# A change to a kernel

A Trainium2 kernel in Tile for eight cores. Each change is traced through the code before it is run; then its result is given, and at the end why.

## The inputs

From the reference program:

~~~python
kernel_name = 'mk_sandwich_d1_jaxref_r8_5bbef2'
~~~

The reference program's inputs, by name, type and shape, before any split over the cores:

~~~text
L0_attn_hidden_states: bfloat16 [1, 1024, 512]
L0_attn_in_proj_w: bfloat16 [18560, 512]
L0_attn_conv_w: bfloat16 [10240, 1, 4]
L0_attn_conv_b: bfloat16 [10240]
L0_attn_dt_bias: bfloat16 [128]
L0_attn_A_log: bfloat16 [128]
L0_attn_D: bfloat16 [128]
L0_attn_norm_weight: bfloat16 [8192]
L0_attn_out_proj_w: bfloat16 [512, 8192]
L0_ffn_W_gate: bfloat16 [1376, 512]
L0_ffn_W_up: bfloat16 [1376, 512]
L0_ffn_W_down: bfloat16 [512, 1376]
~~~

## The kernel

This version passes the check below. Lines that stand in the diff are not repeated here, as marked.

~~~python
from concourse import mybir
# ... lines 2 to 10 stand in the diff
ACT = mybir.ActivationFunctionType
ALU = mybir.AluOpType
RG = [list(range(8))]
ALL = ("core_a", "core_b", "hbm")
L, HID, INTER, FF = 1024, 512, 8192, 1376
NCH = 8
EPS = 1e-5
def input_shard_spec():
    return {
        "L0_attn_out_proj_w": (None, ALL),
        "L0_attn_norm_weight": (ALL,),
    }
def kernel(tc, ins, outs):
    nc = tc.nc
    V, S, G, PE, SP = nc.vector, nc.scalar, nc.gpsimd, nc.tensor, nc.sync
    x = ins["L0_attn_hidden_states"][0]
    W = ins["L0_attn_in_proj_w"]
    cw_d = ins["L0_attn_conv_w"]
    cb_d = ins["L0_attn_conv_b"]
    Wo = ins["L0_attn_out_proj_w"]
    nw_d = ins["L0_attn_norm_weight"]
    Wg, Wu, Wd = ins["L0_ffn_W_gate"], ins["L0_ffn_W_up"], ins["L0_ffn_W_down"]
# ... lines 33 to 303 stand in the diff
        for a in range(4):
# ... lines 305 to 319 stand in the diff
            pu = pmm.tile([128, 4, 128], F32, name="mm")
            for wT, pp in ((wgT, pg), (wuT, pu)):
                for i in range(n):
                    f = f0 + i
# ... lines 324 to 330 stand in the diff
                V.tensor_tensor(hT[0:m, f0 + a : f0 + b, :], hg[0:m, a:b, :], pu[0:m, a:b, :], ALU.mult)
        fp = pop.tile([128, HID], F32, name="op")
        for f in range(11):
# ... lines 334 to 340 stand in the diff
        ov = outs[0][0].rearrange("(c s i) d -> s c i d", c=8, s=8)
        for s in range(8):
            (SP, S)[s % 2].dma_start(out=ov[s], in_=every[:, s, :])
~~~

## The check

Each version is built for the chip and then run in the instruction-level simulator with its race detector on. The run must end, and the outputs must be finite and agree with the reference within bounds. A version can fail by a data race, a semaphore race, a deadlock, NaN or inf, wrong values, a read of memory that it has not written, or a refusal by the build. The simulator fills memory that was never written with NaN and refuses most reads of bytes that still belong to an earlier tile. Tile gives a tile its slot at its first write; tiles of one tag take their slots in the order in which the code first writes them, while other ready work may be reordered; a deadlock over slots is found when the kernel is built.

## Change 1, to the kernel above

~~~diff
--- before.py
+++ after.py
@@ -2,9 +2,8 @@
 import concourse.bass as bass
 from concourse.masks import make_identity
 from concourse.kernels.custom_comms.mesh import (
-    tile_mesh_alltoall_device,
-    tile_mesh_reducescatter_device,
     tile_mesh_allgather_device,
+    tile_mesh_einops_device,
 )
 F32 = mybir.dt.float32
 BF = mybir.dt.bfloat16
@@ -33,271 +32,452 @@
     with (
         tc.sbuf_pool(name="cst", bufs=1) as cst,
         tc.sbuf_pool(name="wrk", bufs=2) as wrk,
-        tc.sbuf_pool(name="rp", bufs=3) as rp,
-        tc.psum_pool(name="pmm", bufs=2) as pmm,
-        tc.psum_pool(name="pex", bufs=2) as pex,
-        tc.psum_pool(name="py", bufs=1) as py,
-        tc.psum_pool(name="pst", bufs=1) as pst,
+        tc.sbuf_pool(name="w1", bufs=1) as w1,
+        tc.sbuf_pool(name="w3", bufs=3) as w3,
+        tc.psum_pool(name="pmm", bufs=3) as pmm,
+        tc.psum_pool(name="ppa", bufs=2) as ppa,
         tc.psum_pool(name="ptp", bufs=1) as ptp,
         tc.psum_pool(name="pop", bufs=1) as pop,
+        tc.psum_pool(name="pmi", bufs=1) as pmi,
         tc.tile_pool(name="dr", bufs=1, space=bass.MemoryType.DRAM) as dr,
+        tc.manual_schedule(),
     ):
+        xs = cst.tile([128, NCH, HID], BF, name="xs")
+        xv = x.rearrange("(c p) d -> p c d", p=128)
+        ldx = lambda c: SP.dma_start(out=xs[:, c : c + 2, :], in_=xv[:, c : c + 2, :])
+        ldx(0), ldx(2)
         pid_s = SP.partition_id()
         pid_a = S.partition_id()
-        pid_g = G.partition_id()
-        xs = cst.tile([128, NCH, HID], BF, name="xs")
-        xv = x.rearrange("(c p) d -> p c d", p=128)
-        for c in range(0, NCH, 2):
-            SP.dma_start(out=xs[:, c : c + 2, :], in_=xv[:, c : c + 2, :])
         hsW = dr.tile([1024, HID], BF, name="hsW")
         gtW = dr.tile([1024, HID], BF, name="gtW")
         hsv = W[INTER : 2 * INTER, :].rearrange("(j r p) d -> r j p d", r=8, p=64)
         gtv = W[0:INTER, :].rearrange("(j r p) d -> r j p d", r=8, p=64)
-        for i in range(4):
-            S.dma_start(
-                out=hsW[i * 256 : (i + 1) * 256, :].rearrange("(a j p) d -> a j p d", a=1, p=64),
-                in_=hsv[bass.ds(pid_a, 1), 4 * i : 4 * i + 4],
+        def gather(eng, pid, dst, src, i, n):
+            eng.dma_start(
+                out=dst[i * n * 64 : (i + 1) * n * 64, :].rearrange("(a j p) d -> a j p d", a=1, p=64),
+                in_=src[bass.ds(pid, 1), n * i : n * i + n],
             )
-        for i in range(2):
-            S.dma_start(
-                out=gtW[i * 512 : (i + 1) * 512, :].rearrange("(a j p) d -> a j p d", a=1, p=64),
-                in_=gtv[bass.ds(pid_a, 1), 8 * i : 8 * i + 8],
-            )
-        cw = cst.tile([128, 10, 4], BF, name="cw")
-        cb = cst.tile([128, 10], BF, name="cb")
-        dcol = cst.tile([128, 8], BF, name="dcol")
-        cwv = cw_d[0:INTER].rearrange("(q hh r p) o k -> r hh p q (o k)", hh=2, r=8, p=64)
-        cbv = cb_d[0:INTER].rearrange("(q hh r p) -> r hh p q", hh=2, r=8, p=64)
-        dv = ins["L0_attn_D"].rearrange("(q hh r) -> r hh q", hh=2, r=8)
-        for hh in range(2):
-            sl = slice(64 * hh, 64 * hh + 64)
-            G.dma_start(out=cw[sl, 0:8, :], in_=cwv[bass.ds(pid_g, 1), hh].rearrange("a p q k -> (a p) q k"))
-            G.dma_start(out=cb[sl, 0:8], in_=cbv[bass.ds(pid_g, 1), hh].rearrange("a p q -> (a p) q"))
-            G.dma_start(out=dcol[sl, :], in_=dv[bass.ds(pid_g, 1), hh].broadcast_to([64, 8]))
-        for i in range(2):
-            base = INTER + 1024 * i
-            G.dma_start(out=cw[:, 8 + i, :], in_=cw_d[bass.ds(base + pid_g * 128, 128)].rearrange("p o k -> p (o k)"))
-            G.dma_start(out=cb[:, 8 + i : 9 + i], in_=cb_d[bass.ds(base + pid_g * 128, 128)].rearrange("(p o) -> p o", o=1))
-        dtb = cst.tile([128, 16], BF, name="dtb")
-        alog = cst.tile([128, 16], BF, name="alog")
-        for t, nm in ((dtb, "L0_attn_dt_bias"), (alog, "L0_attn_A_log")):
-            v = ins[nm].rearrange("(j r) -> r j", r=8)
-            G.dma_start(out=t[:], in_=v[bass.ds(pid_g, 1)].broadcast_to([128, 16]))
-        nwT = cst.tile([128, 8], BF, name="nwT")
-        nwv = nw_d.rearrange("(hh q p) -> hh p q", hh=2, p=64)
-        for hh in range(2):
-            G.dma_start(out=nwT[64 * hh : 64 * hh + 64, :], in_=nwv[hh])
+        ident = cst.tile([128, 128], BF, name="ident")
+        make_identity(nc, ident[:])
+        pid_g = G.partition_id()
+        gather(S, pid_a, hsW, hsv, 0, 4)
+        gather(S, pid_a, hsW, hsv, 1, 4)
         whs = cst.tile([128, 4, 1024], BF, name="whs")
         wgt = cst.tile([128, 4, 1024], BF, name="wgt")
         wB = cst.tile([128, 4, 128], BF, name="wB")
         wC = cst.tile([128, 4, 128], BF, name="wC")
         wdt = cst.tile([128, 4, 16], BF, name="wdt")
         dtv = W[2 * INTER + 2048 :, :].rearrange("(j r) d -> r j d", r=8)
-        SP.dma_start_transpose(wdt[:], dtv[bass.ds(pid_s, 1)].rearrange("a j d -> (a j) d"))
+        def tr_hs(i):
+            SP.dma_start_transpose(whs[:, :, i * 256 : (i + 1) * 256], hsW[i * 256 : (i + 1) * 256, :])
+        def tr_gt(i):
+            SP.dma_start_transpose(wgt[:, :, i * 512 : (i + 1) * 512], gtW[i * 512 : (i + 1) * 512, :])
         SP.dma_start_transpose(wB[:], W[bass.ds(2 * INTER + pid_s * 128, 128), :])
         SP.dma_start_transpose(wC[:], W[bass.ds(2 * INTER + 1024 + pid_s * 128, 128), :])
-        for i in range(4):
-            SP.dma_start_transpose(whs[:, :, i * 256 : (i + 1) * 256], hsW[i * 256 : (i + 1) * 256, :])
-        for i in range(2):
-            SP.dma_start_transpose(wgt[:, :, i * 512 : (i + 1) * 512], gtW[i * 512 : (i + 1) * 512, :])
-        woN = cst.tile([128, 8, HID], BF, name="woN", tag="xs")
-        SP.dma_start_transpose(woN[:], Wo[:, :])
-        wgT = cst.tile([128, 4, FF], BF, name="wgT")
-        wuT = cst.tile([128, 4, FF], BF, name="wuT")
-        wdT = cst.tile([128, 11, HID], BF, name="wdT")
-        SP.dma_start_transpose(wgT[:], Wg[:, :])
-        SP.dma_start_transpose(wuT[:], Wu[:, :])
-        SP.dma_start_transpose(wdT[:, 0:10, :], Wd[:, 0:1280])
-        wdl = cst.tile([128, 4, 96], BF, name="wdl")
-        S.dma_start(out=wdl[:], in_=Wd[:, 1280:FF].rearrange("(a p) f -> p a f", p=128))
-        woT = cst.tile([128, 8, HID], BF, name="woT")
+        ldx(4), ldx(6)
+        SP.dma_start_transpose(wdt[:], dtv[bass.ds(pid_s, 1)].rearrange("a j d -> (a j) d"))
+        gather(SP, pid_s, hsW, hsv, 2, 4)
+        gather(SP, pid_s, hsW, hsv, 3, 4)
+        tr_hs(0), tr_hs(1)
+        gather(SP, pid_s, gtW, gtv, 0, 8)
+        gather(SP, pid_s, gtW, gtv, 1, 8)
+        tr_hs(2), tr_hs(3), tr_gt(0), tr_gt(1)
+        cw = cst.tile([128, 10, 4], BF, name="cw")
+        cb = cst.tile([128, 10], BF, name="cb")
+        dcol = cst.tile([128, 8], BF, name="dcol")
+        dtb = cst.tile([128, 16], BF, name="dtb")
+        alog = cst.tile([128, 16], BF, name="alog")
+        nwT = cst.tile([128, 8], BF, name="nwT")
+        cwv = cw_d[0:INTER].rearrange("(q hh r p) o k -> r hh p q (o k)", hh=2, r=8, p=64)
+        cbv = cb_d[0:INTER].rearrange("(q hh r p) -> r hh p q", hh=2, r=8, p=64)
+        dv = ins["L0_attn_D"].rearrange("(q hh r) -> r hh q", hh=2, r=8)
+        nwv = nw_d.rearrange("(hh q p) -> hh p q", hh=2, p=64)
+        bcw = cw_d[INTER:].rearrange("(i r p) o k -> r p i (o k)", i=2, r=8)
+        bcb = cb_d[INTER:].rearrange("(i r p) -> r p i", i=2, r=8)
+        G.dma_start(out=cw[:, 8:10, :], in_=bcw[bass.ds(pid_g, 1)].rearrange("a p i k -> (a p) i k"))
+        for t, nm in ((dtb, "L0_attn_dt_bias"), (alog, "L0_attn_A_log")):
+            v = ins[nm].rearrange("(j r) -> r j", r=8)
+            G.dma_start(out=t[:], in_=v[bass.ds(pid_g, 1)].broadcast_to([128, 16]))
         for hh in range(2):
-            for q in range(2):
-                S.dma_start(
-                    out=woT[64 * hh : 64 * hh + 64].rearrange("p (i q) d -> p q i d", q=2)[:, q],
-                    in_=woN[64 * q : 64 * q + 64, 4 * hh : 4 * hh + 4, :],
-                )
-        xo = cst.tile([128, HID], BF, name="xo")
-        xov = x.rearrange("(c s i) d -> s c i d", c=8, s=8)
-        S.dma_start(out=xo[:], in_=xov[bass.ds(pid_a, 1)].rearrange("a c i d -> (a c) i d"))
-        ident = cst.tile([128, 128], BF, name="ident")
-        make_identity(nc, ident[:])
+            sl = slice(64 * hh, 64 * hh + 64)
+            G.dma_start(out=cw[sl, 0:8, :], in_=cwv[bass.ds(pid_g, 1), hh].rearrange("a p q k -> (a p) q k"))
+        G.dma_start(out=cb[:, 8:10], in_=bcb[bass.ds(pid_g, 1)].rearrange("a p i -> (a p) i"))
+        for hh in range(2):
+            sl = slice(64 * hh, 64 * hh + 64)
+            G.dma_start(out=cb[sl, 0:8], in_=cbv[bass.ds(pid_g, 1), hh].rearrange("a p q -> (a p) q"))
         tri = cst.tile([128, 128], BF, name="tri")
         G.memset(tri[:], 1.0)
         G.affine_select(out=tri[:], in_=tri[:], compare_op=ALU.is_ge, fill=0.0, base=0, pattern=[[1, 128]], channel_multiplier=-1)
         upp = cst.tile([128, 128], BF, name="upp")
         G.memset(upp[:], 1.0)
         G.affine_select(out=upp[:], in_=upp[:], compare_op=ALU.is_gt, fill=0.0, base=0, pattern=[[-1, 128]], channel_multiplier=1)
-        ones = cst.tile([128, 128], BF, name="ones")
-        V.memset(ones[:], 1.0)
         diag = cst.tile([128, 10, 4, 128], BF, name="diag")
-        for q in (8, 9, 0, 1, 2, 3, 4, 5, 6, 7):
+        def mk_diag(q):
             G.tensor_tensor(
                 diag[:, q], ident[:, None, :].broadcast_to([128, 4, 128]),
                 cw[:, q, :, None].broadcast_to([128, 4, 128]), ALU.mult)
+        for q in (8, 9, 0, 1, 2):
+            mk_diag(q)
+        for hh in range(2):
+            sl = slice(64 * hh, 64 * hh + 64)
+            G.dma_start(out=dcol[sl, :], in_=dv[bass.ds(pid_g, 1), hh].broadcast_to([64, 8]))
+            G.dma_start(out=nwT[sl, :], in_=nwv[hh])
+        for q in (3, 4, 5, 6, 7):
+            mk_diag(q)
+        ones = cst.tile([128, 128], BF, name="ones")
+        V.memset(ones[:], 1.0)
+        mhalf = cst.tile([128, 1], F32, name="mhalf")
+        V.memset(mhalf[:], -0.5)
+        epst = cst.tile([128, 1], F32, name="epst")
+        V.memset(epst[:], EPS)
+        mi = pmi.tile([128, 4, 128], F32, name="mi")
+        xnT = cst.tile([128, 4, L], BF, name="xnT")
+        mvx = cst.tile([128, NCH, 2], F32, name="mvx")
+        rsx = cst.tile([128, NCH], F32, name="rsx")
+        def ln_stats(c):
+            for i in (c, c + 1):
+                st = wrk.tile([128, 6], F32, name="st_x")
+                V.bn_stats(st[:], xs[:, i, :])
+                V.bn_aggr(mvx[:, i, :], st[:])
+            S.activation(out=rsx[:, c : c + 2], in_=mvx[:, c : c + 2, 1], func=ACT.Sqrt, bias=epst[:])
+        def ln_norm(c):
+            V.reciprocal(rsx[:, c : c + 2], rsx[:, c : c + 2])
+            for i in (c, c + 1):
+                xn = wrk.tile([128, HID], BF, name="xn")
+                V.tensor_scalar(xn[:], xs[:, i, :], mvx[:, i, 0:1], rsx[:, i : i + 1], ALU.subtract, ALU.mult)
+                tp = pmm.tile([128, 4, 128], BF, name="xt", tag="mm")
+                for k in range(4):
+                    PE.transpose(tp[:, k, :], xn[:, k * 128 : (k + 1) * 128], ident[:])
+                S.activation(out=xnT[:, :, i * 128 : (i + 1) * 128], in_=tp[:], func=ACT.Copy)
+        dtx = cst.tile([128, NCH, 16], F32, name="dtx")
+        dta = cst.tile([128, NCH, 16], F32, name="dta")
+        ea = cst.tile([128, 16], F32, name="ea")
+        dt = cst.tile([128, NCH, 16], F32, name="dt")
+        av = cst.tile([128, NCH, 16], BF, name="av")
+        dec = cst.tile([128, 2, NCH, 16], F32, name="dec")
+        ddt = cst.tile([128, NCH, 16], F32, name="ddt")
+        fT = cst.tile([16, NCH, 128], BF, name="fT")
+        fD = dr.tile([16, NCH, 128], BF, name="fD")
+        def dt_part1():
+            dtp = mi[:, 0].rearrange("p (c j) -> p c j", c=NCH)
+            for c in range(NCH):
+                for k in range(4):
+                    PE.matmul(dtp[:, c, :], lhsT=xnT[:, k, c * 128 : (c + 1) * 128], rhs=wdt[:, k, :], start=(k == 0), stop=(k == 3))
+            V.tensor_tensor(dtx[:], dtp, dtb[:, None, :].broadcast_to([128, NCH, 16]), ALU.add)
+            S.activation(out=ea[:], in_=alog[:], func=ACT.Exp)
+            S.activation(out=dta[:], in_=dtx[:], func=ACT.Abs)
+            S.activation(out=dta[:], in_=dta[:], func=ACT.Exp, scale=-1.0)
+            S.activation(out=dta[:], in_=dta[:], func=ACT.Ln, bias=1.0)
+        def dt_part2():
+            V.scalar_tensor_tensor(dt[:], dtx[:], 0.0, dta[:], ALU.max, ALU.add)
+            V.scalar_tensor_tensor(av[:], dt[:], -1.0, ea[:, None, :].broadcast_to([128, NCH, 16]), ALU.mult, ALU.mult)
+        def dt_part3():
+            dep = ppa.tile([128, 2, NCH, 16], F32, name="pa")
+            PE.matmul(dep[:, 0], lhsT=upp[:], rhs=av[:], start=True, stop=True)
+            PE.matmul(dep[:, 1], lhsT=ones[:], rhs=av[:], start=True, stop=True)
+            S.activation(out=dec[:], in_=dep[:], func=ACT.Exp)
+            for i in range(2):
+                fp_ = ppa.tile([16, 4, 128], F32, name="pa")
+                for j in range(4):
+                    PE.matmul(fp_[:, j, :], lhsT=av[:, 4 * i + j, :], rhs=tri[:], start=True, stop=True)
+                S.activation(out=fT[:, 4 * i : 4 * i + 4, :], in_=fp_[:], func=ACT.Exp)
+            V.tensor_tensor(ddt[:], dt[:], dec[:, 0], ALU.mult)
+            SP.dma_start(out=fD[:], in_=fT[:])
+        hsT = cst.tile([128, 10, L], BF, name="hsT")
+        sg = cst.tile([128, 8, L], BF, name="sg")
+        halo = cst.tile([128, 10, 3], BF, name="halo")
+        raws = {}
+        def proj(hf, q):
+            ts = slice(hf * 512, hf * 512 + 512)
+            raw = raws[hf, q] = w3.tile([128, 3 + 512], BF, name="raw")
+            wsrc = wB[:] if q == 8 else wC[:] if q == 9 else whs[:, :, q * 128 : (q + 1) * 128]
+            ps = pmm.tile([128, 512], F32, name="mm")
+            for k in range(4):
+                PE.matmul(ps[:], lhsT=wsrc[:, k, :], rhs=xnT[:, k, ts], start=(k == 0), stop=(k == 3))
+            if hf == 0:
+                V.memset(raw[:, 0:3], 0.0)
+            else:
+                V.tensor_copy(raw[:, 0:3], halo[:, q, :])
+            V.tensor_copy(raw[:, 3:515], ps[:])
+            if hf == 0:
+                V.tensor_copy(halo[:, q, :], raw[:, 512:515])
+        def conv(hf, q):
+            ts = slice(hf * 512, hf * 512 + 512)
+            raw = raws[hf, q]
+            ps2 = ppa.tile([128, 512], F32, name="pa")
+            for k in range(4):
+                PE.matmul(ps2[:], lhsT=diag[:, q, k, :], rhs=raw[:, k : k + 512], start=(k == 0), stop=(k == 3))
+            S.activation(out=hsT[:, q, ts], in_=ps2[:], func=ACT.Silu, bias=cb[:, q : q + 1])
+        def gate(hf, q):
+            ts = slice(hf * 512, hf * 512 + 512)
+            ps = pmm.tile([128, 512], F32, name="mm")
+            for k in range(4):
+                PE.matmul(ps[:], lhsT=wgt[:, k, q * 128 : (q + 1) * 128], rhs=xnT[:, k, ts], start=(k == 0), stop=(k == 3))
+            S.activation(out=sg[:, q, ts], in_=ps[:], func=ACT.Silu)
+        yo = cst.tile([128, HID], BF, name="yo")
+        st_ = [dict() for _ in range(NCH)]
+        def mk_r(c):
+            d = st_[c]
+            d["r"] = wrk.tile([128, 16, 128], BF, name="r")
+            G.tensor_tensor(
+                d["r"][:], tri[:, None, :].broadcast_to([128, 16, 128]),
+                av[:, c, :, None].broadcast_to([128, 16, 128]), ALU.mult)
+        def mk_exp(c):
+            d = st_[c]
+            todo = [("dtE", dt[:, c])]
+            if c < NCH - 1:
+                todo.append(("ddE", ddt[:, c]))
+            if 0 < c < NCH - 1:
+                todo.append(("cdE", dec[:, 1, c]))
+            for nm, src in todo:
+                d[nm] = wrk.tile([128, 16, 64], BF, name=nm)
+                G.tensor_copy(d[nm][:], src[:, :, None].broadcast_to([128, 16, 64]))
+        def ld_F(c):
+            st_[c]["Fb"] = wrk.tile([128, 16, 128], BF, name="Fb")
+            SP.dma_start(out=st_[c]["Fb"][:], in_=fD[None, :, c, :].broadcast_to([128, 16, 128]))
+        def mk_E(c, lo=0, hi=4):
+            d = st_[c]
+            if lo == 0:
+                d["E"] = w3.tile([128, 16, 128], BF, name="E")
+            for i in range(lo, hi):
+                pa = ppa.tile([128, 4, 128], F32, name="pa")
+                PE.matmul(pa[:], lhsT=upp[:], rhs=d["r"][:, 4 * i : 4 * i + 4, :], start=True, stop=True)
+                S.activation(out=d["E"][:, 4 * i : 4 * i + 4, :], in_=pa[:], func=ACT.Exp)
+        def tsl(c):
+            return slice(c * 128, c * 128 + 128)
+        def a_pe(c):
+            d = st_[c]
+            ts = tsl(c)
+            PE.matmul(mi[:, 0], lhsT=hsT[:, 8, ts], rhs=hsT[:, 9, ts], start=True, stop=True)
+            tp = ptp.tile([128, 8, 128], BF, name="tp")
+            for q in range(8):
+                PE.transpose(tp[:, q, :], hsT[:, q, ts], ident[:])
+            d["hk"] = w1.tile([128, 16, 64], BF, name="hk")
+            S.activation(out=d["hk"][:], in_=tp[:].rearrange("p q (hh e) -> p (q hh) e", hh=2), func=ACT.Copy)
+            if c < NCH - 1:
+                PE.matmul(mi[:, 1], lhsT=hsT[:, 8, ts], rhs=ident[:], start=True, stop=True)
+        def a_v1(c):
+            d = st_[c]
+            ts = tsl(c)
+            gm = wrk.tile([128, 128], BF, name="gm")
+            V.tensor_tensor(gm[:], mi[:, 0], tri[:], ALU.mult)
+            if c < NCH - 1:
+                d["Bk"] = wrk.tile([128, 128], BF, name="Bk")
+                V.tensor_copy(d["Bk"][:], mi[:, 1])
+            E = d["E"]
+            V.tensor_tensor(E[:], E[:], gm[:, None, :].broadcast_to([128, 16, 128]), ALU.mult)
+        def a_v2(c):
+            d = st_[c]
+            if c < NCH - 1:
+                d["Xd"] = w1.tile([128, 16, 64], BF, name="Xd")
+                V.tensor_tensor(d["Xd"][:], d["hk"][:], d["ddE"][:], ALU.mult)
+            d["X"] = wrk.tile([128, 16, 64], BF, name="X")
+            V.tensor_tensor(d["X"][:], d["hk"][:], d["dtE"][:], ALU.mult)
+        def a_v3(c):
+            d = st_[c]
+            if c > 0:
+                V.tensor_tensor(d["Fb"][:], d["Fb"][:], hsT[:, 9, None, tsl(c)].broadcast_to([128, 16, 128]), ALU.mult)
+        def s_v(c):
+            if 0 < c < NCH - 1:
+                st_[c]["Sd"] = w1.tile([128, 16, 64], BF, name="Sd")
+                V.tensor_tensor(st_[c]["Sd"][:], st_[c - 1]["S"][:], st_[c]["cdE"][:], ALU.mult)
+        def s_pe(c):
+            if c == NCH - 1:
+                return
+            d = st_[c]
+            d["S"] = wrk.tile([128, 16, 64], BF, name="Sbf")
+            for i in range(2):
+                ps = ppa.tile([128, 8, 64], F32, name="st", tag="pa")
+                PE.matmul(ps[:], lhsT=d["Bk"][:], rhs=d["Xd"][:, 8 * i : 8 * i + 8, :], start=True, stop=(c == 0))
+                if c > 0:
+                    PE.matmul(ps[:], lhsT=ident[:], rhs=d["Sd"][:, 8 * i : 8 * i + 8, :], start=False, stop=True)
+                S.activation(out=d["S"][:, 8 * i : 8 * i + 8, :], in_=ps[:], func=ACT.Copy)
+        def y_pe(c, i):
+            d = st_[c]
+            ts = tsl(c)
+            X, M = d["X"], d["E"]
+            if i == 0:
+                d["xg"] = wrk.tile([128, 8, 128], BF, name="xg")
+            yp = pmm.tile([128, 4, 128], F32, name="yp", tag="mm")
+            for qq in range(4):
+                q = 4 * i + qq
+                hv = [(2 * q + hh, slice(64 * hh, 64 * hh + 64)) for hh in range(2)]
+                for h, sl in hv:
+                    PE.matmul(yp[sl, qq, :], lhsT=ddiag[:, q, sl], rhs=hsT[:, q, ts], start=True, stop=False)
+                if c > 0:
+                    for h, sl in hv:
+                        PE.matmul(yp[sl, qq, :], lhsT=st_[c - 1]["S"][:, h, :], rhs=d["Fb"][:, h, :], start=False, stop=False)
+                for h, sl in hv:
+                    PE.matmul(yp[sl, qq, :], lhsT=X[:, h, :], rhs=M[:, h, :], start=False, stop=True)
+            V.tensor_tensor(d["xg"][:, 4 * i : 4 * i + 4, :], yp[:], sg[:, 4 * i : 4 * i + 4, ts], ALU.mult)
+        def a2a(c):
+            d = st_[c]
+            d["xr"] = wrk.tile([128, 8, 128], BF, name="xr")
+            tile_mesh_einops_device(tc, d["xr"][:], d["xg"][:], rearrange="R P S F -> S P R F", replica_groups=RG, stream="a2a")
+        def o_sq(c):
+            sq = st_[c]["sq"] = w1.tile([128, 8, 128], BF, name="sq")
+            V.tensor_tensor(sq[:], st_[c]["xr"][:], st_[c]["xr"][:], ALU.mult)
+        def o_pe(c):
+            d = st_[c]
+            xr, sq = d["xr"], d["sq"]
+            ssp = mi[:, 2, 0:1]
+            for R in range(8):
+                PE.matmul(ssp, lhsT=sq[:, R, :], rhs=ones[:, 0:1], start=(R == 0), stop=(R == 7))
+            op = pop.tile([128, HID], F32, name="op")
+            for R in range(8):
+                PE.matmul(op[:], lhsT=xr[:, R, :], rhs=woT[:, R, :], start=(R == 0), stop=(R == 7))
+            d["ssp"], d["op"] = ssp, op
+        def o_rr(c):
+            d = st_[c]
+            d["rr"] = wrk.tile([128, 1], F32, name="rr")
+            V.tensor_scalar(d["rr"][:], d["ssp"], 1.0 / 1024, EPS, ALU.mult, ALU.add)
+            G.tensor_tensor(d["rr"][:], d["rr"][:], mhalf[:], ALU.pow)
+        def o_rs(c):
+            d = st_[c]
+            yc = wrk.tile([128, HID], BF, name="yc")
+            S.activation(out=yc[:], in_=d["op"][:], func=ACT.Copy, scale=d["rr"][:])
+            tile_mesh_einops_device(tc, yo[16 * c : 16 * c + 16, :], yc[:], reduce="R (S p) f -> S p f", op=ALU.add, replica_groups=RG, stream="rs")
+        ln_stats(0), ln_stats(2)
+        ln_norm(0), ln_norm(2)
+        proj(0, 8)
+        ln_stats(4), ln_stats(6)
+        proj(0, 9)
+        ln_norm(4)
+        conv(0, 8)
+        ln_norm(6)
+        dt_part1()
+        proj(0, 0)
+        conv(0, 9)
+        proj(0, 1)
+        dt_part2()
+        mk_r(0)
+        conv(0, 0)
+        proj(0, 2)
+        mk_r(1)
+        conv(0, 1)
+        proj(0, 3)
+        conv(0, 2)
+        dt_part3()
+        woN = cst.tile([128, 8, HID], BF, name="woN", tag="xs")
+        SP.dma_start_transpose(woN[:], Wo[:, :])
+        ld_F(1)
+        wgT = cst.tile([128, 4, FF], BF, name="wgT")
+        wuT = cst.tile([128, 4, FF], BF, name="wuT")
+        wdT = cst.tile([128, 11, HID], BF, name="wdT")
+        SP.dma_start_transpose(wgT[:], Wg[:, :])
+        woT = cst.tile([128, 8, HID], BF, name="woT")
+        for hh in range(2):
+            for q in range(2):
+                SP.dma_start(
+                    out=woT[64 * hh : 64 * hh + 64].rearrange("p (i q) d -> p q i d", q=2)[:, q],
+                    in_=woN[64 * q : 64 * q + 64, 4 * hh : 4 * hh + 4, :],
+                )
+        SP.dma_start_transpose(wuT[:], Wu[:, :])
+        SP.dma_start_transpose(wdT[:, 0:10, :], Wd[:, 0:1280])
+        wdl = cst.tile([128, 4, 96], BF, name="wdl")
+        SP.dma_start(out=wdl[:], in_=Wd[:, 1280:FF].rearrange("(a p) f -> p a f", p=128))
+        xo = cst.tile([128, HID], BF, name="xo")
+        xov = x.rearrange("(c s i) d -> s c i d", c=8, s=8)
+        SP.dma_start(out=xo[:], in_=xov[bass.ds(pid_s, 1)].rearrange("a c i d -> (a c) i d"))
+        ld_F(2)
+        mk_exp(0)
+        mk_E(0)
+        proj(0, 4)
         ddiag = cst.tile([128, 8, 128], BF, name="ddiag")
         G.tensor_tensor(
             ddiag[:], ident[:, None, :].broadcast_to([128, 8, 128]),
             dcol[:, :, None].broadcast_to([128, 8, 128]), ALU.mult)
-        V.tensor_tensor(woT[:], woT[:], nwT[:, :, None].broadcast_to([128, 8, HID]), ALU.mult)
-        mhalf = cst.tile([128, 1], F32, name="mhalf")
-        V.memset(mhalf[:], -0.5)
-        def ln_stats(src, tag):
-            st = wrk.tile([128, 6], F32, name="st_" + tag)
+        mk_E(1)
+        mk_exp(1)
+        mk_r(2)
+        conv(0, 3)
+        proj(0, 5)
+        conv(0, 4)
+        proj(0, 6)
+        conv(0, 5)
+        proj(0, 7)
+        conv(0, 6)
+        gate(0, 0)
+        conv(0, 7)
+        a_pe(0)
+        gate(0, 1)
+        a_v1(0)
+        gate(0, 2)
+        a_v2(0)
+        s_v(0)
+        for q in range(3, 8):
+            gate(0, q)
+        nwF = cst.tile([128, 8], F32, name="nwF")
+        V.tensor_copy(nwF[:], nwT[:])
+        for R in range(8):
+            V.tensor_scalar(woT[:, R, :], woT[:, R, :], nwF[:, R : R + 1], None, ALU.mult)
+        fill = []
+        for i, q in enumerate((8, 9, 0, 1, 2, 3, 4, 5, 6, 7)):
+            fill.append(lambda q=q: proj(1, q))
+            if i > 0:
+                fill.append(lambda q=(8, 9, 0, 1, 2, 3, 4, 5, 6, 7)[i - 1]: conv(1, q))
+        g = [lambda q=q: gate(1, q) for q in range(8)]
+        fill += [g[0], lambda: conv(1, 7)] + g[1:]
+        def run(n):
+            for _ in range(n):
+                if fill:
+                    fill.pop(0)()
+        def slot(c, nf):
+            s_pe(c)
+            run(nf)
+            if c + 1 < NCH:
+                a_pe(c + 1)
+            y_pe(c, 0)
+            run(nf)
+            y_pe(c, 1)
+            if c >= 1:
+                o_sq(c - 1)
+            a2a(c)
+            if c + 1 < NCH:
+                a_v1(c + 1)
+                s_v(c + 1)
+                run(nf)
+                a_v2(c + 1)
+            if c >= 1:
+                o_pe(c - 1)
+                o_rr(c - 1)
+            if c + 1 < NCH:
+                a_v3(c + 1)
+            run(nf)
+            if c >= 1:
+                o_rs(c - 1)
+            if 2 <= c + 2 < NCH:
+                mk_exp(c + 2)
+                if c >= 1:
+                    ld_F(c + 2)
+            if c + 3 < NCH:
+                mk_r(c + 3)
+        slot(0, 2)
+        mk_E(2)
+        slot(1, 2)
+        mk_E(3)
+        slot(2, 2)
+        run(2)
+        mk_E(4)
+        slot(3, 1)
+        run(100)
+        mk_E(5)
+        slot(4, 0)
+        mk_E(6)
+        slot(5, 0)
+        mk_E(7)
+        slot(6, 0)
+        slot(7, 0)
+        o_sq(7), o_pe(7), o_rr(7), o_rs(7)
+        def ln_apply(src, tag, dt_=F32):
+            st = w1.tile([128, 6], F32, name="st_" + tag)
             V.bn_stats(st[:], src)
-            mv = wrk.tile([128, 2], F32, name="mv_" + tag)
+            mv = w1.tile([128, 2], F32, name="mv_" + tag)
             V.bn_aggr(mv[:], st[:])
-            rs = wrk.tile([128, 1], F32, name="rs_" + tag)
-            V.tensor_scalar(rs[:], mv[:, 1:2], EPS, None, ALU.add)
-            G.tensor_tensor(rs[:], rs[:], mhalf[:], ALU.pow)
-            return mv, rs
-        xnT = cst.tile([128, 4, L], BF, name="xnT")
-        for c in range(NCH):
-            mv, rs = ln_stats(xs[:, c, :], "x")
-            xn = wrk.tile([128, HID], BF, name="xn")
-            V.tensor_scalar(xn[:], xs[:, c, :], mv[:, 0:1], rs[:], ALU.subtract, ALU.mult)
-            tp = ptp.tile([128, 4, 128], BF, name="tp")
-            for k in range(4):
-                PE.transpose(tp[:, k, :], xn[:, k * 128 : (k + 1) * 128], ident[:])
-            S.activation(out=xnT[:, :, c * 128 : (c + 1) * 128], in_=tp[:], func=ACT.Copy)
-        dtp = pst.tile([128, NCH, 16], F32, name="st")
-        for c in range(NCH):
-            for k in range(4):
-                PE.matmul(dtp[:, c, :], lhsT=xnT[:, k, c * 128 : (c + 1) * 128], rhs=wdt[:, k, :], start=(k == 0), stop=(k == 3))
-        dtx = cst.tile([128, NCH, 16], F32, name="dtx")
-        V.tensor_tensor(dtx[:], dtp[:], dtb[:, None, :].broadcast_to([128, NCH, 16]), ALU.add)
-        dta = cst.tile([128, NCH, 16], F32, name="dta")
-        S.activation(out=dta[:], in_=dtx[:], func=ACT.Abs)
-        S.activation(out=dta[:], in_=dta[:], func=ACT.Exp, scale=-1.0)
-        S.activation(out=dta[:], in_=dta[:], func=ACT.Ln, bias=1.0)
-        dt = cst.tile([128, NCH, 16], F32, name="dt")
-        V.tensor_scalar(dt[:], dtx[:], 0.0, None, ALU.max)
-        V.tensor_tensor(dt[:], dt[:], dta[:], ALU.add)
-        ea = cst.tile([128, 16], F32, name="ea")
-        S.activation(out=ea[:], in_=alog[:], func=ACT.Exp)
-        av = cst.tile([128, NCH, 16], BF, name="av")
-        V.scalar_tensor_tensor(av[:], dt[:], -1.0, ea[:, None, :].broadcast_to([128, NCH, 16]), ALU.mult, ALU.mult)
-        dep = pst.tile([128, 2, NCH, 16], F32, name="st")
-        PE.matmul(dep[:, 0], lhsT=upp[:], rhs=av[:], start=True, stop=True)
-        PE.matmul(dep[:, 1], lhsT=ones[:], rhs=av[:], start=True, stop=True)
-        dec = cst.tile([128, 2, NCH, 16], F32, name="dec")
-        S.activation(out=dec[:], in_=dep[:], func=ACT.Exp)
-        hsT = cst.tile([128, 10, L], BF, name="hsT")
-        sg = cst.tile([128, 8, L], BF, name="sg")
-        halo = cst.tile([128, 10, 3], BF, name="halo")
-        for hf in range(2):
-            ts = slice(hf * 512, hf * 512 + 512)
-            for q in (8, 9, 0, 1, 2, 3, 4, 5, 6, 7):
-                raw = rp.tile([128, 3 + 512], BF, name="raw")
-                if hf == 0:
-                    G.memset(raw[:, 0:3], 0.0)
-                else:
-                    V.tensor_copy(raw[:, 0:3], halo[:, q, :])
-                wsrc = wB[:] if q == 8 else wC[:] if q == 9 else whs[:, :, q * 128 : (q + 1) * 128]
-                ps = pmm.tile([128, 512], F32, name="mm")
-                for k in range(4):
-                    PE.matmul(ps[:], lhsT=wsrc[:, k, :], rhs=xnT[:, k, ts], start=(k == 0), stop=(k == 3))
-                V.tensor_copy(raw[:, 3:515], ps[:])
-                if hf == 0:
-                    V.tensor_copy(halo[:, q, :], raw[:, 512:515])
-                ps2 = pmm.tile([128, 512], F32, name="mm")
-                for k in range(4):
-                    PE.matmul(ps2[:], lhsT=diag[:, q, k, :], rhs=raw[:, k : k + 512], start=(k == 0), stop=(k == 3))
-                S.activation(out=hsT[:, q, ts], in_=ps2[:], func=ACT.Silu, bias=cb[:, q : q + 1])
-        for hf in range(2):
-            ts = slice(hf * 512, hf * 512 + 512)
-            for q in range(8):
-                ps = pmm.tile([128, 512], F32, name="mm")
-                for k in range(4):
-                    PE.matmul(ps[:], lhsT=wgt[:, k, q * 128 : (q + 1) * 128], rhs=xnT[:, k, ts], start=(k == 0), stop=(k == 3))
-                S.activation(out=sg[:, q, ts], in_=ps[:], func=ACT.Silu)
-        yo = cst.tile([128, HID], BF, name="yo")
-        Sbf = None
-        for c in range(NCH):
-            ts = slice(c * 128, c * 128 + 128)
-            r = rp.tile([128, 16, 128], BF, name="r")
-            G.tensor_tensor(
-                r[:], tri[:, None, :].broadcast_to([128, 16, 128]),
-                av[:, c, :, None].broadcast_to([128, 16, 128]), ALU.mult)
-            E = wrk.tile([128, 16, 128], BF, name="E")
-            for i in range(4):
-                pa = pex.tile([128, 4, 128], F32, name="pa")
-                PE.matmul(pa[:], lhsT=upp[:], rhs=r[:, 4 * i : 4 * i + 4, :], start=True, stop=True)
-                S.activation(out=E[:, 4 * i : 4 * i + 4, :], in_=pa[:], func=ACT.Exp)
-            if c > 0:
-                Fb = wrk.tile([128, 16, 128], BF, name="Fb")
-                for i in range(4):
-                    pa = pex.tile([128, 4, 128], F32, name="pa")
-                    PE.matmul(pa[:], lhsT=ones[:], rhs=r[:, 4 * i : 4 * i + 4, :], start=True, stop=True)
-                    S.activation(out=Fb[:, 4 * i : 4 * i + 4, :], in_=pa[:], func=ACT.Exp)
-            gp = ptp.tile([128, 128], F32, name="tp")
-            PE.matmul(gp[:], lhsT=hsT[:, 8, ts], rhs=hsT[:, 9, ts], start=True, stop=True)
-            gm = wrk.tile([128, 128], BF, name="gm")
-            V.tensor_tensor(gm[:], gp[:], tri[:], ALU.mult)
-            M = E
-            V.tensor_tensor(M[:], E[:], gm[:, None, :].broadcast_to([128, 16, 128]), ALU.mult)
-            if c > 0:
-                Cf = Fb
-                V.tensor_tensor(Cf[:], Fb[:], hsT[:, 9, None, ts].broadcast_to([128, 16, 128]), ALU.mult)
-            tp = ptp.tile([128, 8, 128], BF, name="tp")
-            for q in range(8):
-                PE.transpose(tp[:, q, :], hsT[:, q, ts], ident[:])
-            X = wrk.tile([128, 16, 64], BF, name="X")
-            V.tensor_tensor(
-                X[:], tp[:].rearrange("p q (hh e) -> p (q hh) e", hh=2),
-                dt[:, c, :, None].broadcast_to([128, 16, 64]), ALU.mult)
-            if c < NCH - 1:
-                Xd = wrk.tile([128, 16, 64], BF, name="Xd")
-                G.tensor_tensor(Xd[:], X[:], dec[:, 0, c, :, None].broadcast_to([128, 16, 64]), ALU.mult)
-                tb = ptp.tile([128, 128], BF, name="tp")
-                PE.transpose(tb[:], hsT[:, 8, ts], ident[:])
-                Bk = wrk.tile([128, 128], BF, name="Bk")
-                V.tensor_copy(Bk[:], tb[:])
-                if c > 0:
-                    Sd = wrk.tile([128, 16, 64], BF, name="Sd")
-                    G.tensor_tensor(Sd[:], Sbf[:], dec[:, 1, c, :, None].broadcast_to([128, 16, 64]), ALU.mult)
-                Snew = wrk.tile([128, 16, 64], BF, name="Sbf")
-                for i in range(2):
-                    ps = pst.tile([128, 8, 64], F32, name="st")
-                    PE.matmul(ps[:], lhsT=Bk[:], rhs=Xd[:, 8 * i : 8 * i + 8, :], start=True, stop=(c == 0))
-                    if c > 0:
-                        PE.matmul(ps[:], lhsT=ident[:], rhs=Sd[:, 8 * i : 8 * i + 8, :], start=False, stop=True)
-                    S.activation(out=Snew[:, 8 * i : 8 * i + 8, :], in_=ps[:], func=ACT.Copy)
-            xg = wrk.tile([128, 8, 128], BF, name="xg")
-            for i in range(2):
-                yp = py.tile([128, 4, 128], F32, name="yp")
-                for qq in range(4):
-                    q = 4 * i + qq
-                    hv = [(2 * q + hh, slice(64 * hh, 64 * hh + 64)) for hh in range(2)]
-                    for h, sl in hv:
-                        PE.matmul(yp[sl, qq, :], lhsT=ddiag[:, q, sl], rhs=hsT[:, q, ts], start=True, stop=False)
-                    if c > 0:
-                        for h, sl in hv:
-                            PE.matmul(yp[sl, qq, :], lhsT=Sbf[:, h, :], rhs=Cf[:, h, :], start=False, stop=False)
-                    for h, sl in hv:
-                        PE.matmul(yp[sl, qq, :], lhsT=X[:, h, :], rhs=M[:, h, :], start=False, stop=True)
-                V.tensor_tensor(xg[:, 4 * i : 4 * i + 4, :], yp[:], sg[:, 4 * i : 4 * i + 4, ts], ALU.mult)
-            if c < NCH - 1:
-                Sbf = Snew
-            xr = wrk.tile([128, 8, 128], BF, name="xr")
-            tile_mesh_alltoall_device(tc, xr[:], xg[:], replica_groups=RG)
-            sq = wrk.tile([128, 8, 128], BF, name="sq")
-            V.tensor_tensor(sq[:], xr[:], xr[:], ALU.mult)
-            ssp = ptp.tile([128, 1], F32, name="tp")
-            for R in range(8):
-                PE.matmul(ssp[:], lhsT=sq[:, R, :], rhs=ones[:, 0:1], start=(R == 0), stop=(R == 7))
-            rr = wrk.tile([128, 1], F32, name="rr")
-            V.tensor_scalar(rr[:], ssp[:], 1.0 / 1024, EPS, ALU.mult, ALU.add)
-            G.tensor_tensor(rr[:], rr[:], mhalf[:], ALU.pow)
-            op = pop.tile([128, HID], F32, name="op")
-            for R in range(8):
-                PE.matmul(op[:], lhsT=xr[:, R, :], rhs=woT[:, R, :], start=(R == 0), stop=(R == 7))
-            yc = wrk.tile([128, HID], BF, name="yc")
-            V.tensor_scalar(yc[:], op[:], rr[:], None, ALU.mult)
-            tile_mesh_reducescatter_device(tc, yo[16 * c : 16 * c + 16, :], yc[:], "R (S p) f -> S p f", replica_groups=RG)
-        def ln_apply(src, tag, dt_=F32):
-            mv, rs = ln_stats(src, tag)
-            o = wrk.tile([128, HID], dt_, name="lno_" + tag, tag="lno")
+            rs = w1.tile([128, 1], F32, name="rs_" + tag)
+            S.activation(out=rs[:], in_=mv[:, 1:2], func=ACT.Sqrt, bias=epst[:])
+            V.reciprocal(rs[:], rs[:])
+            o = w1.tile([128, HID], dt_, name="lno_" + tag, tag="lno")
             V.tensor_scalar(o[:], src, mv[:, 0:1], rs[:], ALU.subtract, ALU.mult)
             return o
         wl = ptp.tile([128, 4, 128], BF, name="tp")
@@ -305,15 +485,15 @@
             PE.transpose(wl[0:96, a, :], wdl[:, a, :], ident[:])
         S.activation(out=wdT[0:96, 10, :], in_=wl[0:96].rearrange("p a o -> p (a o)"), func=ACT.Copy)
         ln1 = ln_apply(yo[:], "a")
-        x1 = cst.tile([128, HID], F32, name="x1")
+        x1 = wrk.tile([128, HID], F32, name="x1", tag="xg")
         V.tensor_tensor(x1[:], ln1[:], xo[:], ALU.add)
         z = ln_apply(x1[:], "b", BF)
         zp = ptp.tile([128, 4, 128], BF, name="tp")
         for k in range(4):
             PE.transpose(zp[:, k, :], z[:, k * 128 : (k + 1) * 128], ident[:])
-        zT = cst.tile([128, 4, 128], BF, name="zT")
+        zT = w1.tile([128, 4, 128], BF, name="zT", tag="sq")
         V.tensor_copy(zT[:], zp[:])
-        hT = cst.tile([128, 11, 128], BF, name="hT")
+        hT = wrk.tile([128, 11, 128], BF, name="hT", tag="r")
         for f0 in range(0, 11, 4):
             n = min(4, 11 - f0)
             pg = pmm.tile([128, 4, 128], F32, name="mm")
@@ -324,7 +504,7 @@
                     m = min(128, FF - f * 128)
                     for k in range(4):
                         PE.matmul(pp[0:m, i, :], lhsT=wT[:, k, f * 128 : f * 128 + m], rhs=zT[:, k, :], start=(k == 0), stop=(k == 3))
-            hg = wrk.tile([128, 4, 128], BF, name="hg")
+            hg = wrk.tile([128, 4, 128], BF, name="hg", tag="xn")
             pieces = [(128, 0, n)] if f0 < 8 else [(128, 0, 2), (96, 2, 3)]
             for m, a, b in pieces:
                 S.activation(out=hg[0:m, a:b, :], in_=pg[0:m, a:b, :], func=ACT.Silu)
@@ -334,7 +514,7 @@
             m = min(128, FF - f * 128)
             PE.matmul(fp[:], lhsT=hT[0:m, f, :], rhs=wdT[0:m, f, :], start=(f == 0), stop=(f == 10))
         ln2 = ln_apply(fp[:], "c")
-        res = cst.tile([128, HID], BF, name="res")
+        res = wrk.tile([128, HID], BF, name="res", tag="yc")
         V.tensor_tensor(res[:], ln2[:], x1[:], ALU.add)
         every = cst.tile([128, 8, HID], BF, name="every", tag="xs")
         tile_mesh_allgather_device(tc, every[:], res[:], "R p f -> S p R f", replica_groups=RG)
~~~

### Trace

1. Hunks in order.
   - The imports drop alltoall and reducescatter and add `tile_mesh_einops_device`.
   - The pools become `cst`, `wrk`(2), `w1`(1), `w3`(3), with PSUM `pmm`(3), `ppa`(2), `ptp`, `pop` and `pmi`, plus `tc.manual_schedule()`.
   - Loads are reordered and gathers split between S and SP.
   - The body becomes functions called in software-pipelined order. `fD`/`fT` replace the `ones` matmul for `Fb`. `hk`, `dtE`, `ddE` and `cdE` are new, and `mi` is one shared bank.
   - The tail retags `x1`(xg), `zT`(sq), `hT`(r), `hg`(xn) and `res`(yc).

2. PSUM space. `pmm` 3 + `ppa` 2 + `ptp` 1 + `pop` 1 + `pmi` 1 = 8 banks. Each tile is at most 2 KiB: `tp` is 8·128·2 = 2048, `mi` 4·128·4 = 2048, `fp_` 2048. The Trainium skill gives 8 banks of 2 KiB per partition, so it fits exactly.

3. SBUF space in bytes per partition, small tiles rounded to 32.
   - `cst`: xs, whs, wgt, xnT, woT 40960; wB, wC, yo, xo, dec 5120; hsT 20480; sg 16384; diag 10240; wgT, wuT 22016; wdT 11264; ddiag, fT 4096; dtx, dta, dt, ddt 2048; ident, tri, upp, ones, av 1280; wdl 768; small tiles about 700. Sum about 135360.
   - `wrk`: st_x 32, xn 1024, r and Fb 8192, dtE, ddE, cdE, X, Sbf, xg, xr 14336, gm and Bk 512, rr 32, yc 1024 = 25152, doubled 50304.
   - `w1`: hk, Xd, Sd, sq, lno 10240 plus 288 = 10528. `w3`: (1056 + 4096)·3 = 15456.
   - Total about 211648 against about 208 KiB. The same sum over the old pools gives roughly 212100, so growth is not positive. Any helper scratch is unseen.

4. Does in-order emission deadlock on slots? It does not where a slot's previous tile has its last access written before the new tile's first write.
   - `r` (2): r0, r1, then `mk_E(0)`, `mk_E(1)`, then `mk_r(2)`. Slot 0 ends with `mk_r(3)` in r1's place, already read. `mk_E(2)` precedes `mk_r(4)` in slot 1, and `mk_E(5)` precedes `mk_r(7)` in slot 4.
   - `E` (3): E3 replaces E0 after `y_pe(0,1)`.
   - `Fb` (2): `ld_F(3)` at the end of slot 1 replaces Fb1, last read by `y_pe(1,1)`.
   - `dtE` (2): `mk_exp(2)` at the end of slot 0 replaces the one read in `a_v2(0)`. cdE3 replaces cdE1, read by `s_v(1)` in slot 0.
   - `Sbf` (2): S2 in slot 2 replaces S0, last read by `y_pe(1)`.
   - `xr` (2): xr2 replaces xr0, read by `o_pe(0)` in slot 1.
   - `hk`, `Xd`, `Sd`, `sq` (1): each is read before the next slot writes it, for example Xd0 by `s_pe(0)` before `a_v2(1)`.
   - `raw` (3): at most two open, as each conv trails by one or two projections.
   All of these dependencies point backward in program order, so no cycle appears.

5. Does the fill queue run in time? It holds 10 projections, 9 convs, gate 0, conv 7 and 7 gates: 28. `slot` calls `run(nf)` four times, so slots 0 to 2 take 24 and `run(2)` reaches 26. `conv(1,7)` is item 21, before `a_pe(4)` in slot 3. The last gates go in slot 3, and `y_pe(4,...)` reads `sg` later. Half 1 is written before its reads.

6. Is the shared bank `mi` corrupted by start flags? `dtp` groups run one after another, each k = 0..3 unbroken. `mi[:, 0]` and `mi[:, 1]` are single matmuls with start. `ssp` runs R = 0..7 without another `mi` matmul between. The Trainium skill says first_mm clears bits, not data, so a finished neighbour keeps its value. V reads `mi[:, 0]` and `mi[:, 1]` in `a_v1` after both writes. Tile orders same-bank accesses of two engines within the tensor, so no collision follows. For c = 7 slice 1 is neither written nor read.

7. Is the new decay right? `fp_` = av[:, c, :].T @ tri; `tri` keeps l >= k, giving the inclusive cumulative sum over k per head. The old code put `ones` against tri·av: the same sum. `fT` half i covers chunks 4i..4i+3. `fD` is written whole on SP before `ld_F(1)`; it is a Tile DRAM tile, so the read waits on completion. Values match to bf16.

8. State arithmetic. `Xd` = hk·(dt·dec0), the former X·dec0. `Sd` = S·cdE from `dec[:, 1, c]`. `mi[:, 1]` = hsT8.T @ ident equals the former transpose. The extra bf16 roundings of dt and decay are about 0.4 percent, similar to existing ones; the LayerNorms limit their scale.

9. LayerNorm. `Sqrt` with `bias=epst[:]` then `V.reciprocal` gives (var + eps)^-0.5. `rsx` pairs c, c+1 come from `mvx[:, c:c+2, 1]`, both aggregated first. `proj(0,8)` needs chunks 0 to 3, done by `ln_norm(0)` and `ln_norm(2)`; `dt_part1` follows `ln_norm(6)`. `epst` and `mhalf` are memset earlier.

10. Loads. `gather` with n = 4 fills rows 256i from src 4i..4i+3, as before; n = 8 likewise. `pid_s`, `pid_a` and `pid_g` each stay on their own engine. `bcw` reads row INTER + 1024i + 128r + p, equal to the old base. All transposes issue from SP, one stream. They are written before any mesh call, and Tile serializes transposes with remote sends.

11. Weights. `woN` reuses `xs` after `ln_norm(6)`'s last read. `woT` is scaled per R by `nwF`, whose source `nwT` arrives by G DMA; `o_pe(0)` comes later. `every` follows the `woN` readers.

12. Mesh calls. `"R P S F -> S P R F"` sends `xg[:, S, :]` to core S at index R. Core S then holds channels S·1024 + hh·512 + R·64 + p, which matches `woT[64hh+p, R]`. `"R (S p) f -> S p f"` keeps the old reduction string with add. Streams `a2a` and `rs` overlap; the helper's signals are not shown, and the verdict cannot rest on them.

13. Operand rules. GpSimd touches no PSUM: `mk_exp`, `mk_r` and `rr` are SBUF. `a_v1` and the `xg` multiply have one PSUM input each. `yc` is a ScalarE Copy with a [128,1] fp32 scale, a legal pointer operand.

14. Tail. `ln1`, `z` and `ln2` share one `lno` slot. `x1` reads `ln1` before `z` is written, and the transposes read `z` before `ln2`. `x1` takes an `xg` slot of 2048 bytes, an exact fit, and nothing later evicts it. `hT` at 2816 fits in `r`.

15. Weighing. No fault was found. The riskiest new access is the slot reuse under fixed order, above all `Fb` reloaded from `fD`. It is closed by `ld_F(c + 2)` standing after `y_pe(c, 1)` in `slot`. The remaining doubt is the tight SBUF total and the unseen einops helper. The forecast is a pass.

Verdict before the run: it passes the check (chance of passing: 77 in 100).

### Result

The version passed the check.

## Why change 1 passed

A near version was refused by the build:

~~~text
ValueError: Not enough space for pool "pmi" with 8 kb per partition, max_allocated=0 in MemoryType.PSUM. There was 1 banks left
Pool allocated at kernel.py:47
~~~

From that version to this one:

~~~diff
--- before.py
+++ after.py
@@ -39,5 +39,5 @@
         tc.psum_pool(name="ptp", bufs=1) as ptp,
         tc.psum_pool(name="pop", bufs=1) as pop,
-        tc.psum_pool(name="pmi", bufs=4) as pmi,
+        tc.psum_pool(name="pmi", bufs=1) as pmi,
         tc.tile_pool(name="dr", bufs=1, space=bass.MemoryType.DRAM) as dr,
         tc.manual_schedule(),
@@ -131,4 +131,5 @@
         epst = cst.tile([128, 1], F32, name="epst")
         V.memset(epst[:], EPS)
+        mi = pmi.tile([128, 4, 128], F32, name="mi")
         xnT = cst.tile([128, 4, L], BF, name="xnT")
         mvx = cst.tile([128, NCH, 2], F32, name="mvx")
@@ -159,9 +160,9 @@
         fD = dr.tile([16, NCH, 128], BF, name="fD")
         def dt_part1():
-            dtp = pmi.tile([128, NCH, 16], F32, name="mi")
+            dtp = mi[:, 0].rearrange("p (c j) -> p c j", c=NCH)
             for c in range(NCH):
                 for k in range(4):
                     PE.matmul(dtp[:, c, :], lhsT=xnT[:, k, c * 128 : (c + 1) * 128], rhs=wdt[:, k, :], start=(k == 0), stop=(k == 3))
-            V.tensor_tensor(dtx[:], dtp[:], dtb[:, None, :].broadcast_to([128, NCH, 16]), ALU.add)
+            V.tensor_tensor(dtx[:], dtp, dtb[:, None, :].broadcast_to([128, NCH, 16]), ALU.add)
             S.activation(out=ea[:], in_=alog[:], func=ACT.Exp)
             S.activation(out=dta[:], in_=dtx[:], func=ACT.Abs)
@@ -248,6 +249,5 @@
             d = st_[c]
             ts = tsl(c)
-            d["gp"] = pmi.tile([128, 128], F32, name="mi")
-            PE.matmul(d["gp"][:], lhsT=hsT[:, 8, ts], rhs=hsT[:, 9, ts], start=True, stop=True)
+            PE.matmul(mi[:, 0], lhsT=hsT[:, 8, ts], rhs=hsT[:, 9, ts], start=True, stop=True)
             tp = ptp.tile([128, 8, 128], BF, name="tp")
             for q in range(8):
@@ -256,14 +256,13 @@
             S.activation(out=d["hk"][:], in_=tp[:].rearrange("p q (hh e) -> p (q hh) e", hh=2), func=ACT.Copy)
             if c < NCH - 1:
-                d["tb"] = pmi.tile([128, 128], BF, name="tb", tag="mi")
-                PE.transpose(d["tb"][:], hsT[:, 8, ts], ident[:])
+                PE.matmul(mi[:, 1], lhsT=hsT[:, 8, ts], rhs=ident[:], start=True, stop=True)
         def a_v1(c):
             d = st_[c]
             ts = tsl(c)
             gm = wrk.tile([128, 128], BF, name="gm")
-            V.tensor_tensor(gm[:], d["gp"][:], tri[:], ALU.mult)
+            V.tensor_tensor(gm[:], mi[:, 0], tri[:], ALU.mult)
             if c < NCH - 1:
                 d["Bk"] = wrk.tile([128, 128], BF, name="Bk")
-                V.tensor_copy(d["Bk"][:], d["tb"][:])
+                V.tensor_copy(d["Bk"][:], mi[:, 1])
             E = d["E"]
             V.tensor_tensor(E[:], E[:], gm[:, None, :].broadcast_to([128, 16, 128]), ALU.mult)
@@ -322,7 +321,7 @@
             d = st_[c]
             xr, sq = d["xr"], d["sq"]
-            ssp = pmi.tile([128, 1], F32, name="ss", tag="mi")
+            ssp = mi[:, 2, 0:1]
             for R in range(8):
-                PE.matmul(ssp[:], lhsT=sq[:, R, :], rhs=ones[:, 0:1], start=(R == 0), stop=(R == 7))
+                PE.matmul(ssp, lhsT=sq[:, R, :], rhs=ones[:, 0:1], start=(R == 0), stop=(R == 7))
             op = pop.tile([128, HID], F32, name="op")
             for R in range(8):
@@ -332,5 +331,5 @@
             d = st_[c]
             d["rr"] = wrk.tile([128, 1], F32, name="rr")
-            V.tensor_scalar(d["rr"][:], d["ssp"][:], 1.0 / 1024, EPS, ALU.mult, ALU.add)
+            V.tensor_scalar(d["rr"][:], d["ssp"], 1.0 / 1024, EPS, ALU.mult, ALU.add)
             G.tensor_tensor(d["rr"][:], d["rr"][:], mhalf[:], ALU.pow)
         def o_rs(c):
~~~

PSUM space is what the near version broke. The Trainium skill gives 8 banks of 2 KiB per partition. The pools `pmm` (3), `ppa` (2), `ptp` (1) and `pop` (1) take 7, so one bank remains for `pmi`, and `tc.psum_pool(name="pmi", bufs=1)` takes exactly that one.

The near version had `bufs=4`, which is 4 banks or 8 KiB. The message says the same: "8 kb per partition" and "There was 1 banks left". The deciding rule, that a pool must fit in the banks left, comes from the message.

The other hunks let one bank suffice: `mi = pmi.tile([128, 4, 128], F32, name="mi")` is a single 2 KiB tile whose slices replace the `gp`, `tb`, `ss` and `dtp` tiles. With `bufs=1` alone, under `manual_schedule` the `tb` transpose of `a_pe(1)` would wait on PE for the only slot, held by `gp`, while the read of `gp` in `a_v1(1)` stands on V behind the `xg` multiplies of `y_pe(0, ...)`, whose matmuls stand behind that transpose on PE, which would likely deadlock (not run).

Sharing the bank is sound because each group finishes before the next start. As step 6 says, a first matmul clears the written bits and not the data, so a finished slice survives. The `tb` transpose became a matmul of bf16 operands against `ident` with fp32 output, matching the F32 tile.

On a chip. No chip run of this version is shown, and a pass in the simulator leaves that open.

The trace in hindsight. The forecast was right. Step 2 decided it: 3 + 2 + 1 + 1 + 1 = 8 banks, the sum that the near version broke with 11. Step 6 closed the shared bank.

No step's conclusion is found false. One detail of step 4 is off: each conv trails its own projection by at most one further projection, never two, and the bound of two open `raw` tiles still holds. The recounts agree: 211648 bytes of SBUF in step 3, 28 fill items with 24 and then 26 popped in step 5, and the slot turns of step 4.

Steps 3 and 12 left the unseen mesh helper open, for its scratch space and its signals. The pass settles both doubts for the build and the simulator, and also the small rounding differences of step 8 within the check's bounds. Step 15 named `Fb` as the riskiest access, while the near version failed over banks.

To carry over. When a change redraws the PSUM pools, add `bufs` times banks per tag over all pools open at the same time against 8. Where several results then share one bank, check that each accumulation group ends before another starts there in the same quadrant and that each slice is read before it is rewritten.
